# A change to a kernel

A Trainium2 kernel in Tile. Each change is traced through the code before it is run; then its result is given, and at the end why.

## The inputs

From the reference program:

~~~python
kernel_name = 'mk_seq_postln_d1_jaxref_r4_c45933'
_drawn_inputs = setup_inputs
def setup_inputs(seed: int=0):
    np.random.seed(seed)
    _w = jnp.asarray
    def _L0_attn_setup():
        import jax, jax.numpy as jnp
        import numpy as np
        K_FACTOR = 0.5
        key = jax.random.key(seed)
        k1, k2, k3, k4 = jax.random.split(key, 4)
        B, S, H, I = (1, 512, 1024, 2752)
        x = jax.random.normal(k1, (B, S, H), dtype=jnp.float32)
        w_gate = jax.random.normal(k2, (I, H), dtype=jnp.float32) * 0.02
        w_up = jax.random.normal(k3, (I, H), dtype=jnp.float32) * 0.02
        w_down = jax.random.normal(k4, (H, I), dtype=jnp.float32) * 0.02
        return {'x': x, 'w_gate': w_gate, 'w_up': w_up, 'w_down': w_down}
    _L0_attn_in = _L0_attn_setup()
    def _L0_ffn_setup():
        import jax, jax.numpy as jnp
        import numpy as np
        LORA_SCALING = 1.0 / 2.0
        def _qlora_linear(x, wq, A, B):
            w = jnp.tile(wq, (1, 4))
            base = x @ w.T
            lora = x @ A.T @ B.T
            return base + lora * LORA_SCALING
        key = jax.random.key(seed)
        ks = jax.random.split(key, 10)
        d, h, r = (1024, 2752, 2)
        return {'x': jax.random.normal(ks[0], (16, 1, d), dtype=jnp.float32), 'w1q': jax.random.normal(ks[1], (h, d // 4), dtype=jnp.float32) * 0.02, 'a1': jax.random.normal(ks[2], (r, d), dtype=jnp.float32) * 0.02, 'b1': jax.random.normal(ks[3], (h, r), dtype=jnp.float32) * 0.02, 'w3q': jax.random.normal(ks[4], (h, d // 4), dtype=jnp.float32) * 0.02, 'a3': jax.random.normal(ks[5], (r, d), dtype=jnp.float32) * 0.02, 'b3': jax.random.normal(ks[6], (h, r), dtype=jnp.float32) * 0.02, 'w2q': jax.random.normal(ks[7], (d, h // 4), dtype=jnp.float32) * 0.02, 'a2': jax.random.normal(ks[8], (r, h), dtype=jnp.float32) * 0.02, 'b2': jax.random.normal(ks[9], (d, r), dtype=jnp.float32) * 0.02}
    _L0_ffn_in = _L0_ffn_setup()
    _d = {'L0_attn_x': _L0_attn_in['x'], 'L0_attn_w_gate': _L0_attn_in['w_gate'], 'L0_attn_w_up': _L0_attn_in['w_up'], 'L0_attn_w_down': _L0_attn_in['w_down'], 'L0_ffn_w1q': _L0_ffn_in['w1q'], 'L0_ffn_a1': _L0_ffn_in['a1'], 'L0_ffn_b1': _L0_ffn_in['b1'], 'L0_ffn_w3q': _L0_ffn_in['w3q'], 'L0_ffn_a3': _L0_ffn_in['a3'], 'L0_ffn_b3': _L0_ffn_in['b3'], 'L0_ffn_w2q': _L0_ffn_in['w2q'], 'L0_ffn_a2': _L0_ffn_in['a2'], 'L0_ffn_b2': _L0_ffn_in['b2']}
    _x0 = _d['L0_attn_x']
    _d['L0_attn_x'] = jax.random.normal(jax.random.fold_in(jax.random.key(seed), 1), (2, 1024, 1024), dtype=_x0.dtype)
    del _x0
    return _d
def setup_inputs(seed=0):
    import zlib
    import numpy as np
    out = dict(_drawn_inputs(seed))
    spreads = {}
    factors = {'L0_ffn_a1': 8.0,
     'L0_ffn_b1': 8.0,
     'L0_ffn_a3': 8.0,
     'L0_ffn_b3': 8.0,
     'L0_ffn_a2': 8.0,
     'L0_ffn_b2': 8.0}
    for name, (base, spread) in spreads.items():
        noise = np.random.default_rng([zlib.crc32(name.encode()), seed]).standard_normal(out[name].shape)
        drawn = base * np.exp(spread * noise) if base else spread * noise
        out[name] = jnp.asarray(drawn.astype(out[name].dtype))
    for name, factor in factors.items():
        out[name] = (out[name] * factor).astype(out[name].dtype)
    return out
~~~

## The kernel

This version passes the check below.

~~~python
from contextlib import ExitStack
import concourse.bass as bass
import concourse.tile as tile
from concourse import mybir
from concourse.masks import make_identity
F = mybir.dt.float32
R = mybir.dt.float32r
I32 = mybir.dt.int32
BF = mybir.dt.bfloat16
U8 = mybir.dt.uint8
I8 = mybir.dt.int8
ALU = mybir.AluOpType
AF = mybir.ActivationFunctionType
PSUM = bass.MemoryType.PSUM
DRAM = bass.MemoryType.DRAM
P = 128
H = 1024
NI = 2752
KZ = NI // 2
KQ = NI // 4
KC = H // P
BW = 344
NB = NI // BW
NU = NB // 2
KH = KC // 2
CW = KH * BW
AHEAD = 3
LOADS = 5
DB = (512, 512, 512, 384, 384, 448)
GT = 4
NPR = GT // 2
EPS = 1e-5
NPASS = 6
AIM = 8.0
T0 = 0.7528
SLOPE = 0.000528
TKAT = (0, "g", 0)
CACHED = ("T1", "T2", "T3", "T4")
GATE = (("A11", "B11"), ("S2", "T2"), ("S3", "T3"), ("S1", "T1"), ("A12", "B21"), ("S4", "B22"), ("A22", "T4"))
G0 = ("B11", "B12", "B22", "B21")
UP = ("B11", "B21", "B12", "B22")
T_AT = ([("T1", "B12", "B11")], [("T2", "B22", "T1")], [("T3", "B22", "B12")], [], [], [], [("T4", "B21", "T2")])
LOV = ()
WDG = 0
WARM = 48
TAILC = ((0, 512), (512, 768), (768, 1024))
class Ring:
    def __init__(self, n, slots, dt):
        self.n, self.slots, self.dt = n, slots, dt
    def get(self):
        pool, tag, w = self.slots[0]
        self.slots = self.slots[1:] + self.slots[:1]
        return pool.tile([P, w], self.dt, tag=tag, name=self.n)
    def drop(self, pool):
        self.slots = [x for x in self.slots if x[0] is not pool]
class Kern:
    def __init__(self, tc, A, O):
        self.tc, self.nc, self.A, self.O = tc, tc.nc, A, O
        self.nt = A["xt"].shape[0]
        self.x_seen = False
        self.lasta = self.lastv = self.lastd = None
        self.cache, self.wd_d, self.wd_g, self.wst = {}, {}, {}, []
    def run(self):
        tc, nc = self.tc, self.nc
        nt = self.nt
        ng = nt // GT
        with ExitStack() as es:
            self.es = es
            self.const = es.enter_context(tc.tile_pool(name="const", bufs=1))
            self.dram = es.enter_context(tc.tile_pool(name="scr", bufs=1, space=DRAM))
            self.sm = es.enter_context(tc.tile_pool(name="sm", bufs=3))
            self.ident = self.const.tile([P, P], F, name="ident")
            make_identity(nc, self.ident)
            self.mhalf = self.const.tile([P, 1], F, name="mhalf")
            nc.gpsimd.memset(self.mhalf, -0.5)
            self.sp_d, self.mp_d = (
                [self.dram.tile([P, 2, NI], F, name=f"{n}{t}") for t in range(nt // 2)] for n in ("s_d", "m_d")
            )
            self.s_d, self.m_d = ([d[t // 2][:, t % 2] for t in range(nt)] for d in (self.sp_d, self.mp_d))
            self.k_d = [self.dram.tile([P, NI], U8, name=f"k_d{t}") for t in range(nt)]
            self.iota = self.const.tile([P, 8], F, name="iota")
            for i in range(8):
                nc.gpsimd.memset(self.iota[:, i : i + 1], 2.0 * i + 2.5)
            self.x_d = [self.dram.tile([P, H], F, name=f"x_d{t}") for t in range(nt)]
            tk_es, x_es, ev_es, dp_es = ExitStack(), ExitStack(), ExitStack(), ExitStack()
            self.tk = tk_es.enter_context(tc.tile_pool(name="tk", bufs=1, side="right"))
            self.xp = x_es.enter_context(tc.tile_pool(name="xp", bufs=1, side="right"))
            self.wp = es.enter_context(tc.tile_pool(name="wp", bufs=1))
            self.ev = ev_es.enter_context(tc.tile_pool(name="ev", bufs=1))
            self.wr = Ring("wr", [(self.wp, "wr%d" % i, CW) for i in range(3)], F)
            self.wh, self.wl = (Ring(n, [(self.wp, "%s%d" % (n, i), CW) for i in range(4)], R) for n in ("wh", "wl"))
            self.tw_d = {
                (u, b): [self.dram.tile([P, CW], F, name=f"tw{u}{b}{n}") for n in "hl"] for u in range(NU) for b in CACHED
            }
            self.q1, self.q2, self.x2 = [], [], {}
            ps_es = ExitStack()
            psa = ps_es.enter_context(tc.tile_pool(name="psa", bufs=1, space=PSUM))
            self.pair = lambda: psa.tile([P, 2, 512], F, tag="mm", bufs=4, name="mm")
            self.half = []
            self.tpb = self.tp_half
            warm = self.tpb()
            for i in range(WARM):
                nc.tensor.matmul(warm[:, i % 4, :], self.ident, self.ident, start=True, stop=True)
            self.gate_up()
            self.lasta = self.lastv = self.lastd = None
            ps_es.close()
            psb = es.enter_context(tc.tile_pool(name="psb", bufs=1, space=PSUM, reuse_waits="tile"))
            self.pair = lambda: psb.tile([P, 2, 512], F, tag="mm", bufs=3, name="mm")
            self.tpb = lambda: psb.tile([P, 4, P], F, tag="tp", bufs=2, name="tp")
            x_es.close()
            ev_es.close()
            self.wp2 = es.enter_context(tc.tile_pool(name="wp2", bufs=1, reuse_waits="tile"))
            self.dp = dp_es.enter_context(tc.tile_pool(name="dp", bufs=1, reuse_waits="tile"))
            self.dp2 = dp_es.enter_context(tc.tile_pool(name="dp2", bufs=1, reuse_waits="tile"))
            dp3_es = ExitStack()
            dp3 = dp3_es.enter_context(tc.tile_pool(name="dp3", bufs=1, side="right", reuse_waits="tile"))
            self.acc = Ring("acc", [(self.dp2, f"acc{i}", H) for i in range(5)] + [(dp3, f"acc{i}", H) for i in range(5, 8)], F)
            for r, n in ((self.wh, "wh"), (self.wl, "wl")):
                r.slots += [(self.wp2, n + "x", H), (self.dp2, n + "y", H)]
            list(self.d0)
            for g in range(1, ng - 1):
                list(self.down(g))
            list(self.tkg)
            self.acc.drop(dp3)
            dp3_es.close()
            tk_es.close()
            self.fp = es.enter_context(tc.tile_pool(name="fp", bufs=1, side="right", reuse_waits="tile"))
            self.ffn_consts()
            list(self.down(ng - 1, f1=2))
            self.dp_es, self.fp2 = dp_es, None
            for g in range(ng):
                self.ffn(g)
            self.flush()
    def item(self, load, prep, mm, a1, a2):
        load()
        self.q1.append((prep, mm, a2))
        while len(self.q1) > a1:
            self.advance()
    def advance(self):
        prep, mm, a2 = self.q1.pop(0)
        prep()
        self.q2.append(mm)
        while len(self.q2) > a2:
            self.q2.pop(0)()
    def flush(self):
        while self.q1:
            self.advance()
        while self.q2:
            self.q2.pop(0)()
    def split(self, hi, lo, raw, eng=None, pool=False):
        if pool:
            self.nc.gpsimd.tensor_scalar(hi, raw, 1.0, 0.0, ALU.mult, ALU.add)
        else:
            self.lasta = self.nc.scalar.copy(hi, raw)
        (eng or self.nc.gpsimd).tensor_tensor(lo, raw, hi.bitcast(F), ALU.subtract)
    def tp_half(self):
        if not self.half:
            ps = self.pair()
            self.half = [ps[:, j].rearrange("p (a b) -> p a b", a=4) for j in range(2)]
        return self.half.pop(0)
    def x_raw(self, g):
        nc, V = self.nc, self.nc.vector
        t2 = self.tk.tile([P, NI], F, tag="a2", name="xt")
        for p in range(NPR):
            raw = self.tk.tile([P, NI], F, tag=("a1", "a3")[p], name="xr")
            a = [raw[:, i * KH * P : (i + 1) * KH * P] for i in range(5)] + [t2[:, p * KH * P : (p + 1) * KH * P]]
            self.xfull[p] = raw
            self.xraw[p] = dict(zip(("A11", "A12", "A21", "A22", "S1", "S2"), a))
        for h in range(1 if g else 2):
            for p in range(NPR):
                for j in range(2):
                    k0, k1 = (0, KC) if g else (h * KH, h * KH + KH)
                    o = self.xfull[p][:, j * H + k0 * P : j * H + k1 * P]
                    nc.sync.dma_start(o.rearrange("p (a b) -> p a b", b=P), self.A["xt"][g * GT + 2 * p + j][:, k0:k1, :])
            if h == 0:
                yield
    def x_slot(self, op):
        V, sub = self.nc.vector, ALU.subtract
        for p in range(NPR):
            r = self.xraw[p]
            if op == "S2":
                V.tensor_tensor(r["S1"], r["A21"], r["A22"], ALU.add)
                V.tensor_tensor(r["S2"], r["S1"], r["A11"], sub)
            elif op == "S3":
                V.tensor_tensor(r["S1"], r["A11"], r["A21"], sub)
            elif op == "S4":
                V.tensor_tensor(r["S2"], r["A12"], r["S2"], sub)
            src = r.get(op, r[{"S3": "S1", "S4": "S2"}.get(op, "S1")])
            hl = [self.xp.tile([P, KH, P], R, tag=f"{n}{op}{p}", name="x" + n) for n in "hl"]
            self.split(*(x.rearrange("p a b -> p (a b)") for x in hl), src, V)
            self.xs[p, op] = hl
    def form(self, i):
        g, u, w, k = self.steps[i]
        return 0 if w == "u" or g + u == 0 else 2 if g == 0 else 1
    def w_load(self, i):
        nc = self.nc
        g, u, w, k = self.steps[i]
        f = self.form(i)
        b = GATE[k][1] if f else (G0 if w == "g" else UP)[k]
        W = self.A["wg" if w == "g" else "wu"]
        def load(q):
            r = self.wr.get()
            k0, n0 = (int(q[1]) - 1) * KH, int(q[2]) - 1
            self.lastd = nc.sync.dma_start(r.rearrange("p (a b) -> p a b", a=KH), W[2 * u + n0][:, k0 : k0 + KH, :])
            return r
        if f == 2:
            if k == 0:
                self.wb = {q: load(q) for q in G0}
            self.wraw.append(self.wb)
        elif f and u == 0 and b in CACHED:
            r = self.wr.get()
            self.lastd = nc.sync.dma_start(r, self.tw_d[u, b][0])
            self.wraw.append(r)
        elif f and b in CACHED:
            self.wraw.append(None)
        else:
            self.wraw.append(load(b))
    def w_prep(self, i):
        nc, V = self.nc, self.nc.vector
        g, u, w, k = self.steps[i]
        f = self.form(i)
        b = GATE[k][1] if f else (G0 if w == "g" else UP)[k]
        raw = self.wraw.pop(0)
        hl = self.wh.get(), self.wl.get()
        self.wq.append(hl)
        if raw is None:
            for x, d in zip(hl, self.tw_d[u, b]):
                nc.sync.dma_start(x.bitcast(F), d)
            return
        if g + u == 0 and w == "g":
            self.b0[b] = raw
        if f == 2:
            if k == 0:
                tt = [self.tk.tile([P, 2, CW], F, tag=t, name="tw") for t in ("a0", "a1")]
                self.tt = {f"T{j + 1}": tt[j // 2][:, j % 2] for j in range(4)}
            for o, x, y in T_AT[k]:
                V.tensor_tensor(self.tt[o], raw[x], raw.get(y, self.tt.get(y)), ALU.subtract)
            raw = raw.get(b, self.tt.get(b))
        self.split(*hl, raw, V if i == 0 else nc.gpsimd)
        if g + u == 0 and w == "g" and k:
            if k == 1:
                tt = [self.tk.tile([P, 2, CW], F, tag=t, name="tw") for t in ("a0", "a1")]
                self.tt = {f"T{j + 1}": tt[j // 2][:, j % 2] for j in range(4)}
            for o, x, y in ((), T_AT[0], T_AT[1] + T_AT[2], T_AT[6])[k]:
                V.tensor_tensor(self.tt[o], self.b0[x], self.b0.get(y, self.tt.get(y)), ALU.subtract)
        if (g, u, w, k) == (0, 0, "u", 3):
            for o in CACHED:
                nc.sync.dma_start(self.tw_d[0, o][0], self.tt[o])
        if f == 2 and b in CACHED:
            for x, d in zip(hl, self.tw_d[u, b]):
                nc.sync.dma_start(d, x.bitcast(F))
    def gate_up(self):
        nc, V = self.nc, self.nc.vector
        ng = self.nt // GT
        self.steps = [(g, u, w, k) for g in range(ng) for u in range(NU) for w in "gu" for k in range(7 if w == "g" and g + u else 4)]
        self.xfull, self.tkg, self.xs, self.xraw, self.wraw, self.wq, self.li, self.wi = {}, None, {}, {}, [], [], 0, 0
        cc, self.b0 = {}, {}
        pss = {}
        xg = self.x_raw(0)
        next(xg)
        for i, (g, u, w, k) in enumerate(self.steps):
            while self.li < min(i + LOADS + 1, len(self.steps)):
                self.w_load(self.li)
                if self.li == 0:
                    list(xg)
                self.li += 1
            while self.wi < min(i + AHEAD + 1, len(self.steps)):
                j = self.steps[self.wi]
                if j[:2] == (0, 0):
                    for op in {("g", 0): ("A11", "A21"), ("g", 1): ("A12", "A22"), ("u", 1): ("S2",), ("u", 2): ("S1", "S3"), ("u", 3): ("S4",)}.get(j[2:], ()):
                        self.x_slot(op)
                self.w_prep(self.wi)
                self.wi += 1
            wh, wl = (x.rearrange("p (a b) -> p a b", a=KH) for x in self.wq.pop(0))
            if self.form(i):
                a = GATE[k][0]
                ps = self.pair()[:, :, :BW]
                self.products([(ps[:, p], self.xs[p, a]) for p in range(NPR)], wh, wl, True, True)
                self.post((g, u), k, ps, cc)
            else:
                first = w == "g"
                h = int((G0 if first else UP)[k][1]) - 1
                n = int((G0 if first else UP)[k][2]) - 1
                st, sp = (k < 2, k > 1) if first else (h == 0, h == 1)
                if st:
                    ps = [self.pair()[:, :, :BW] for j in range(2)]
                    pss[n] = ps
                ps = pss[n]
                for j in range(2):
                    self.products([(ps[j][:, p], self.xs[p, f"A{j + 1}{h + 1}"]) for p in range(NPR)], wh, wl, st, sp)
                if sp:
                    (self.up if w == "u" else self.gate)((g, u), n, ps, cc)
            if (u, w) == (NU - 1, "u") and g + 1 < ng:
                for op in (("S2", "S1", "S3", "S4"), (), ("A11", "A21"), ("A12", "A22"))[k]:
                    if op == "S2":
                        list(self.x_raw(g + 1))
                    with self.behind():
                        self.x_slot(op)
            if g and (u, w, k) == TKAT:
                self.tkg = self.topk(g - 1)
            if self.tkg:
                next(self.tkg, None)
            if (g, u, w, k) == (ng - 1, NU - 1, "u", 1):
                self.et = [self.tk.tile([P, NI], d, tag=f"a{j}", name=n) for j, (n, d) in enumerate((("em", F), ("eh", R), ("el", R)))]
                self.d0 = self.down(0, early=3)
                next(self.d0)
    def products(self, outs, wh, wl, start, stop):
        ops = [(o, x[:, q], wh[:, q]) for o, xs in outs for q in range(KH) for x in xs]
        ops += [(o, xs[0][:, q], wl[:, q]) for o, xs in outs for q in range(KH)]
        m = len(outs) * 2 * KH
        for n, (o, l, r) in enumerate(ops):
            self.nc.tensor.matmul(
                o, l, r, start=start and n < m and n % (2 * KH) == 0, stop=stop and n >= m and (n - m) % KH == KH - 1
            )
    def post(self, un, k, x, cc):
        nc, V = self.nc, self.nc.vector
        g, u = un
        if k == 0:
            cc[un] = [self.ev.tile([P, NPR, 2, BW], F, tag=f"cc{t}", bufs=2, name=f"cc{t}") for t in range(2)]
        c = cc[un]
        c11, c12, c21, c22 = (c[i // 2][:, :, i % 2] for i in range(4))
        if k == 0:
            nc.scalar.copy(c11, x)
        elif k == 1:
            self.lastv = V.tensor_tensor(c12, x, c11, ALU.add)
        elif k == 2:
            self.lastv = V.tensor_tensor(c21, x, c12, ALU.add)
        elif k == 3:
            self.lastv = V.tensor_tensor(c12, x, c12, ALU.add)
            self.lastv = V.tensor_tensor(c22, x, c21, ALU.add)
        elif k == 4:
            self.lastv = V.tensor_tensor(c11, x, c11, ALU.add)
        elif k == 5:
            self.lastv = V.tensor_tensor(c12, x, c12, ALU.add)
        else:
            self.lastv = V.tensor_tensor(c21, x, c21, ALU.add)
        if k > 4:
            t = c[k - 5].rearrange("p a b n -> p a (b n)")
            nc.scalar.activation(t, t, AF.Silu)
            self.put(self.sp_d, un, k - 5, c[k - 5])
    def put(self, d, un, t, c):
        g, u = un
        for p in range(NPR):
            self.nc.sync.dma_start(
                d[g * NPR + p][:, t, 2 * u * BW : 2 * (u + 1) * BW], c[:, p].rearrange("p b n -> p (b n)")
            )
    def gate(self, un, b, ps, cc):
        if b:
            cc[un] = [self.ev.tile([P, NPR, 2, BW], F, tag=f"cc{t}", bufs=2, name=f"cc{t}") for t in range(2)]
        for t in range(2):
            self.nc.scalar.activation(cc[un][t][:, :, b], ps[t], AF.Silu)
            if b == 0:
                self.put(self.sp_d, un, t, cc[un][t])
    def up(self, un, b, ps, cc):
        if b == 0:
            self.mt = [self.ev.tile([P, NPR, 2, BW], F, tag=f"cc{t}", bufs=2, name=f"mt{t}") for t in range(2)]
        for t in range(2):
            self.lastv = self.nc.vector.tensor_tensor(self.mt[t][:, :, b], ps[t], cc[un][t][:, :, b], ALU.mult)
            if b:
                self.put(self.mp_d, un, t, self.mt[t])
    def behind(self):
        es = ExitStack()
        for i in (self.lastv, self.lasta):
            if i is not None:
                es.enter_context(self.tc.issue_after(i.ins))
        return es
    def topk(self, g, nact=3):
        nc, tk, sm = self.nc, self.tk, self.sm
        V = nc.vector
        tiles = range(g * GT, (g + 1) * GT)
        row = lambda n, dt=F, bufs=2: sm.tile([P, GT], dt, tag="k" + n, bufs=bufs, name=n)
        pair = lambda n: sm.tile([P, 2, GT], F, tag="k" + n, bufs=2, name=n)
        av = []
        ku = tk.tile([P, GT, NI], U8, tag="ku", name="ku")
        kv = [ku[:, j] for j in range(GT)]
        b = ku.rearrange("p a n -> p (a n)").bitcast(F)
        jk = tk.tile([P, NI], U8, tag="jk", name="jk")
        asum, d = row("asum"), row("d")
        lo, hi, cur = pair("lo"), pair("hi"), pair("cur")
        for j in range(GT + 1):
            if j:
                yield
            for t in (range(2 * j, 2 * j + 2) if j < 2 else ()):
                a = tk.tile([P, NI], F, tag=f"a{t}", name="a")
                for q in range(4):
                    sl = slice(q * KQ, (q + 1) * KQ)
                    nc.sync.dma_start(a[:, sl], self.s_d[tiles[t]][:, sl])
                av.append(a)
            if j:
                with self.behind():
                    nc.scalar.activation(av[j - 1], av[j - 1], AF.Abs, accum_out=asum[:, j - 1 : j])
        yield
        V.memset(lo[:, 0], 0.0)
        V.memset(lo[:, 1], float(-NI))
        V.memset(hi[:, 1], float(NI))
        for q in (slice(0, GT - 1), slice(GT - 1, GT)):
            V.tensor_scalar(hi[:, 0, q], asum[:, q], 8.0 / NI, None, ALU.mult)
            V.tensor_scalar(cur[:, 0, q], asum[:, q], T0 / NI, None, ALU.mult)
            V.tensor_scalar(d[:, q], asum[:, q], SLOPE / (2 * NI), None, ALU.mult)
        for p in range(NPASS):
            for j in range(nact):
                m = nact + j
                if j:
                    yield
                with self.behind():
                    t, s = cur[:, 0, j : j + 1], cur[:, 1, j : j + 1]
                    nc.scalar.activation(jk.bitcast(I8), av[j], AF.Sign, bias=t, scale=-1.0, accum_out=s)
                    if m < GT:
                        t, s = cur[:, 0, m : m + 1], cur[:, 1, m : m + 1]
                        V.tensor_scalar(kv[0], av[m], t, None, ALU.is_lt, ALU.add, accum_out=s)
                        V.tensor_scalar(s, s, 2.0, float(-NI), ALU.mult, ALU.add)
            if nact < 3:
                yield
            yield
            up, dn = (sm.tile([P, 2, GT], I32, tag="k" + n, bufs=2, name=n) for n in ("up", "dn"))
            for q in range(2):
                V.tensor_scalar(up[:, q], cur[:, 1], 0.0, None, ALU.is_gt)
                V.tensor_scalar(dn[:, q], cur[:, 1], 0.0, None, ALU.is_le)
            V.copy_predicated(hi, up, cur)
            V.copy_predicated(lo, dn, cur)
            if p == NPASS - 1:
                break
            nxt = pair("cur")
            t = nxt[:, 0]
            if p < 2:
                V.scalar_tensor_tensor(t, cur[:, 1], AIM, d, ALU.subtract, ALU.mult)
                V.tensor_tensor(t, cur[:, 0], t, ALU.subtract)
                V.tensor_tensor(t, t, lo[:, 0], ALU.max)
                V.tensor_tensor(t, t, hi[:, 0], ALU.min)
            else:
                num, df = row("num"), pair("df")
                V.tensor_scalar(num, lo[:, 1], -1.0, AIM, ALU.mult, ALU.add)
                V.tensor_tensor(df, hi, lo, ALU.subtract)
                V.reciprocal(df[:, 1], df[:, 1])
                V.tensor_tensor(num, num, df[:, 1], ALU.mult)
                V.scalar_tensor_tensor(num, num, 1.0, df[:, 0], ALU.min, ALU.mult)
                V.tensor_tensor(t, num, lo[:, 0], ALU.add)
            cur = nxt
        top = sm.tile([P, GT, 8], F, tag="ktop", bufs=2, name="top")
        for j in range(GT):
            if j:
                yield
            with self.behind():
                V.scalar_tensor_tensor(b, av[j], hi[:, 0, j : j + 1], av[j], ALU.is_lt, ALU.mult)
            yield
            with self.behind():
                V.max(top[:, j], b)
        df = sm.tile([P, GT, 8], F, tag="kdf8", bufs=2, name="df8")
        thr, cnt = row("thr"), row("cnt")
        V.tensor_tensor(
            df, self.iota[:, None, :].to_broadcast([P, GT, 8]),
            hi[:, 1, :, None].to_broadcast([P, GT, 8]), ALU.subtract,
        )
        V.tensor_tensor(df, df, df, ALU.mult)
        V.scalar_tensor_tensor(df, df, 1.0, top, ALU.is_lt, ALU.mult)
        V.tensor_reduce(thr, df, mybir.AxisListType.X, ALU.add)
        for j in range(GT):
            yield
            with self.behind():
                V.tensor_scalar(
                    kv[j], av[j], thr[:, j : j + 1], None, ALU.is_ge, ALU.add, accum_out=cnt[:, j : j + 1]
                )
        yield
        bad, fl, ft = row("bad"), sm.tile([P, 32], F, tag="kfl", bufs=1, name="fl"), sm.tile([P, 32], F, tag="kft", bufs=1, name="ft")
        V.tensor_scalar(bad, cnt, float(NI - KZ), None, ALU.not_equal)
        V.memset(fl, 0.0)
        V.tensor_reduce(fl[:, 0:1], bad, mybir.AxisListType.X, ALU.max)
        V.transpose(ft, fl)
        fr, f4 = sm.tile([P, 1], F, tag="kfr", bufs=1, name="fr"), sm.tile([1, 4], F, tag="kf4", bufs=1, name="f4")
        V.tensor_reduce(fr, ft, mybir.AxisListType.X, ALU.max)
        for q in range(4):
            V.tensor_copy(f4[0:1, q : q + 1], fr[32 * q : 32 * q + 1, :])
        fi = sm.tile([1, 1], I32, tag="kfi", bufs=1, name="fi")
        V.tensor_reduce(fi, f4, mybir.AxisListType.X, ALU.max)
        cand, x, c1 = (sm.tile([P, 1], dt, tag="k" + n, bufs=1, name=n) for n, dt in (("cand", F), ("x", I32), ("c1", F)))
        bit, half = (sm.tile([P, 1], dt, tag="k" + n, bufs=1, name=n) for n, dt in (("bit", F), ("half", I32)))
        with self.tc.tile_critical():
            r = V.value_load(fi[0:1, 0:1])
            with V.If(r != 0):
                for j in range(GT):
                    self.exact(av[j], kv[j], av[j - 1] if j else b, cand, x, c1, bit, half)
        self.lastd = self.lastv = self.lasta = None
        for j, t in enumerate(tiles):
            yield
            with self.tc.issue_after(self.lastd.ins) if self.lastd is not None else ExitStack():
                nc.sync.dma_start(self.k_d[t], kv[j])
    def exact(self, a, kp, b, v, x, c, bit, half):
        V = self.nc.vector
        def do(f, *q, **k):
            f(*q, **k)
            V.drain()
        do(V.memset, v, 2.0)
        do(V.memset, bit, 2.0 ** 30)
        with V.Fori(0, 30):
            do(V.tensor_scalar, kp, a, v, None, ALU.is_lt, ALU.add, accum_out=c)
            do(V.tensor_scalar, x, c, float(KZ), bit, ALU.is_ge, ALU.mult)
            do(V.tensor_scalar, half, bit, 0.5, None, ALU.mult)
            do(V.tensor_tensor, x, x, half, ALU.bitwise_xor)
            do(V.tensor_tensor, v.bitcast(I32), v.bitcast(I32), x, ALU.bitwise_xor)
            do(V.tensor_scalar, bit, bit, 0.5, None, ALU.mult)
        do(V.tensor_scalar, kp, a, v, None, ALU.is_lt, ALU.add, accum_out=c)
        do(V.tensor_scalar, x, c, float(KZ), None, ALU.is_ge)
        do(V.tensor_tensor, v.bitcast(I32), v.bitcast(I32), x, ALU.bitwise_xor)
        do(V.tensor_scalar, kp, a, v, None, ALU.is_lt, ALU.add, accum_out=c)
        do(V.tensor_scalar, c, c, -1.0, float(KZ), ALU.mult, ALU.add)
        do(V.tensor_scalar, b, a, v, None, ALU.is_equal)
        do(V.tensor_tensor_scan, b, b, b, 0.0, ALU.add, ALU.bypass)
        do(V.tensor_scalar, b, b, c, None, ALU.is_gt)
        do(V.scalar_tensor_tensor, b, a, v, b, ALU.is_equal, ALU.mult)
        do(V.scalar_tensor_tensor, kp, a, v, b, ALU.is_gt, ALU.add)
    def layernorm(self, x, act=False, dst=None):
        nc, sm = self.nc, self.sm
        V = nc.vector
        n = 4 if dst is not None else 2
        bn = sm.tile([P, n, 6], F, tag="bn%d" % n, name="bn")
        for j in range(n):
            V.bn_stats(bn[:, j, :], x[:, j * H // n : (j + 1) * H // n])
        mv = sm.tile([P, 2], F, tag="mv", name="mv")
        V.bn_aggr(mv, bn.rearrange("p a b -> p (a b)"))
        ve = sm.tile([P, 1], F, tag="ve", name="ve")
        V.tensor_scalar(ve, mv[:, 1:2], EPS, None, ALU.add)
        y = sm.tile([P, 1], F, tag="y", name="y")
        nc.gpsimd.tensor_tensor(y, ve, self.mhalf, ALU.pow)
        z = sm.tile([P, 1], F, tag="z", name="z")
        V.tensor_scalar(z, y, y, ve, ALU.mult, ALU.mult)
        V.tensor_scalar(z, z, -0.5, 1.5, ALU.mult, ALU.add)
        V.tensor_tensor(y, y, z, ALU.mult)
        if act or dst is not None:
            V.tensor_scalar(z, mv[:, 0:1], -1.0, y, ALU.mult, ALU.mult)
        if act:
            nc.scalar.activation(x, x, AF.Identity, bias=z, scale=y)
        elif dst is not None:
            V.tensor_scalar(x[:, 512:], x[:, 512:], mv[:, 0:1], y, ALU.subtract, ALU.mult)
            nc.scalar.dma_start(dst[:, 512:], x[:, 512:])
            nc.scalar.activation(x[:, :512], x[:, :512], AF.Identity, bias=z, scale=y)
            nc.sync.dma_start(dst[:, :512], x[:, :512])
        else:
            V.tensor_scalar(x, x, mv[:, 0:1], y, ALU.subtract, ALU.mult)
    def weight(self, loads, n, eng=None, pool=False):
        wr = self.wr.get()
        for rows, cols, src in loads:
            dst = wr[rows, cols]
            if len(src.shape) == 3:
                dst = dst.rearrange("p (a b) -> p a b", a=src.shape[1])
            self.nc.sync.dma_start(dst, src)
        wh, wl = self.wh.get(), self.wl.get()
        self.split(wh[:, :n], wl[:, :n], wr[:, :n], eng, pool)
        return wh, wl
    def down(self, g, f1=None, early=0):
        n = 0
        for ib in range(len(DB)):
            if f1 is not None:
                self.f1_tiles(0, ib - f1)
            ws = []
            for t in range(g * GT, (g + 1) * GT):
                st = {"e": n} if n < early else {}
                load = lambda: self.down_load(st, ib, t, n)
                prep = lambda st=st, ib=ib: self.down_prep(st, ib)
                mm = lambda st=st, ib=ib, t=t, ws=ws: self.down_mm(st, ib, t, ws)
                if n < early:
                    load()
                    prep()
                    self.q2.append(mm)
                    if n == early - 1:
                        yield
                        self.down_w(g, ib, ws)
                        for _ in range(0):
                            self.q2.pop(0)()
                else:
                    self.item(lambda: (load(), self.down_w(g, ib, ws)), prep, mm, 2, 3)
                n += 1
                if g == 0 and n == 6:
                    self.tkg = self.topk(self.nt // GT - 1, 2)
                if n > 5 or g:
                    next(self.tkg, None)
        if f1 is not None:
            self.f1_tiles(0, len(DB) - f1)
        yield
    def f1_tiles(self, t0, i):
        if 0 <= i - 1 < GT:
            self.f1_tile2(t0 + i - 1)
        if 0 <= i < GT:
            self.f1_tile(t0 + i)
    def down_w(self, g, ib, ws):
        if ws:
            return
        nc, wd = self.nc, self.A["wd"]
        i0, w = sum(DB[:ib]), DB[ib]
        while self.wst:
            with self.tc.issue_after(self.lastd.ins) if self.lastd is not None else ExitStack():
                for x, d in self.wst.pop(0):
                    nc.sync.dma_start(d, x.bitcast(F))
        for r0 in range(i0, i0 + w, P):
            if r0 in self.wd_d and g > self.wd_g[r0]:
                hl = self.wh.get()[:, :H], self.wl.get()[:, :H]
                for x, d in zip(hl, self.wd_d[r0]):
                    nc.sync.dma_start(x.bitcast(F), d)
                ws.append(hl)
                continue
            full = r0 + P <= i0 + w
            rows = [(slice(0, P), wd[r0 : r0 + P, :])] if full else [(slice(q, q + 64), wd[r0 : r0 + 64, :]) for q in (0, 64)]
            wh, wl = self.weight([(p, slice(0, H), x) for p, x in rows], H, None, g < 2 and r0 == i0)
            hl = wh[:, :H], wl[:, :H]
            ws.append(hl)
            if g != WDG or (r0 // P) % 2:
                continue
            self.wd_g[r0] = g
            self.wd_d[r0] = [self.dram.tile([P, H], F, name=f"wd{r0}{n}") for n in "hl"]
            self.wst.append(list(zip(hl, self.wd_d[r0])))
    def down_load(self, st, ib, t, n):
        nc = self.nc
        i0, w = sum(DB[:ib]), DB[ib]
        x, e = n % 4 > 2, st.get("e")
        if e is not None:
            em = self.et[0]
            m, ub = em[:, e * 512 : (e + 1) * 512], em[:, 1536 + e * 256 : 1792 + e * 256].bitcast(BF)
            u = em[:, 2304 + e * 128 : 2432 + e * 128].bitcast(U8)
        else:
            m = (self.dp2 if x else self.dp).tile([P, 512], F, tag="m", bufs=1 if x else 3, name="m")
            u = self.dp.tile([P, 512], U8, tag="u", bufs=2, name="u")
            ub = self.dp.tile([P, 512], BF, tag="ub", bufs=1, name="ub")
        self.lastd = nc.sync.dma_start(m[:, :w], self.m_d[t][:, i0 : i0 + w])
        nc.sync.dma_start(u[:, :w], self.k_d[t][:, i0 : i0 + w])
        nc.scalar.copy(ub[:, :w], u[:, :w])
        nc.gpsimd.tensor_tensor(m[:, :w], m[:, :w], ub[:, :w], ALU.mult)
        st["m"] = m
        if w % P:
            cm = self.dp2.tile([P, P], R, tag="cm", bufs=2, name="cm")
            self.split(cm[:, 0:64], cm[:, 64:128], m[:, w - 64 : w], pool=True)
            st["cm"] = cm
    def down_prep(self, st, ib):
        nc = self.nc
        dp = None if "e" in st else self.dp
        m, w = st["m"], DB[ib]
        nf = w // P
        tp = self.tpb()
        if "e" in st:
            e = st["e"] * 512
            mh, ml = (x[:, e : e + 512].rearrange("p (a b) -> p a b", a=4) for x in self.et[1:])
        else:
            mh = dp.tile([P, 4, P], R, tag="mh", bufs=4, name="mh")
            ml = dp.tile([P, 4, P], R, tag="ml", bufs=4, name="ml")
        nk = nf
        for c in range(nf):
            nc.tensor.transpose(tp[:, c, :], m[:, c * P : (c + 1) * P], self.ident)
        if w % P:
            nc.tensor.transpose(tp[:, nf, :], st["cm"].bitcast(F), self.ident)
            nk += 1
        self.lasta = nc.scalar.copy(mh[:, :nk], tp[:, :nk])
        self.lastv = nc.vector.tensor_tensor(ml[:, :nf], tp[:, :nf], mh[:, :nf].bitcast(F), ALU.subtract)
        st["m"] = mh, ml
    def run_ops(self, ops, out, tail=False):
        nc = self.nc
        if tail:
            for c0, c1 in TAILC:
                ps = self.pair()[:, 0, : c1 - c0]
                for i, (a, b) in enumerate(ops):
                    nc.tensor.matmul(ps, a, b[:, c0:c1], start=i == 0, stop=i == len(ops) - 1)
                nc.vector.tensor_tensor(out[:, c0:c1], out[:, c0:c1], ps, ALU.add)
            return
        ps = self.pair()
        for i, (a, b) in enumerate(ops):
            for h in range(2):
                nc.tensor.matmul(
                    ps[:, h], a, b[:, h * 512 : (h + 1) * 512], start=i == 0, stop=i == len(ops) - 1
                )
        nc.vector.tensor_tensor(out, out, ps.rearrange("p a b -> p (a b)"), ALU.add)
    def down_mm(self, st, ib, t, ws):
        mh, ml = st["m"]
        if ib == 0:
            acc = self.acc.get()
            with self.tc.issue_after(self.lastd.ins) if self.lastd is not None else ExitStack():
                self.nc.sync.dma_start(acc, self.A["x"][t * P : (t + 1) * P, :])
            self.x2[t] = acc
        ops = []
        for c, (wh, wl) in enumerate(ws):
            if c == DB[ib] // P:
                ops += [(mh[:, c, :], wh), (mh[:, c, :], wl)]
            else:
                ops += [(mh[:, c, :], wh), (mh[:, c, :], wl), (ml[:, c, :], wh)]
        acc = self.x2[t]
        self.run_ops(ops, acc)
        if ib == len(DB) - 1:
            self.layernorm(acc, t >= GT)
            self.nc.sync.dma_start(self.x_d[t], acc)
    def ffn_consts(self):
        nc, fp = self.nc, self.fp
        A = self.A
        self.br = fp.tile([P, NI], R, name="br")
        for b in range(NB):
            bs = slice(b * BW, (b + 1) * BW)
            sv = fp.tile([P, 2, BW], F, tag="sv", bufs=2, name="braw")
            raw, lo = sv[:, 0], sv[:, 1].bitcast(R)
            nc.gpsimd.memset(raw, 0.0)
            for w, n in ((0, "b1t"), (32, "b3t")):
                for i in range(3):
                    nc.sync.dma_start(raw[w + 2 * i : w + 2 * i + 2, :], A[n][:, bs])
            self.split(self.br[:, bs], lo, raw)
            for w in (0, 32):
                nc.sync.dma_start(self.br[w + 2 : w + 4, bs].bitcast(F), lo[w + 2 : w + 4, :].bitcast(F))
        self.abc = fp.tile([P, 4, H], F, name="abc")
        for i in range(4):
            nc.sync.dma_start(
                self.abc[:, i, :], A[("a1", "a3")[i // 2]][i % 2 : i % 2 + 1, :].partition_broadcast(P)
            )
        self.fst, self.c2 = {}, False
    def ffn_consts2(self):
        nc, fp2, A = self.nc, self.fp2, self.A
        self.c2 = True
        self.c2h = fp2.tile([P, H], R, name="c2h")
        self.c2l = fp2.tile([P, H], R, name="c2l")
        raw = self.wr.get()
        nc.gpsimd.memset(raw[96:P, :H], 0.0)
        nc.sync.dma_start(raw[0:48, :H], A["w2t"][640:688, :])
        nc.sync.dma_start(raw[48:96, :H], A["w2t"][640:688, :])
        for i in range(2):
            nc.sync.dma_start(raw[96 + 2 * i : 98 + 2 * i, :H], A["b2t"])
        self.split(self.c2h, self.c2l, raw[:, :H])
    def ffn(self, g):
        tiles = [t for t in range(g * GT, (g + 1) * GT) if t < self.nt]
        for b in range(NB):
            ws = []
            if tiles[-1] + 1 < self.nt:
                if b % 2 == 0:
                    if b:
                        self.f1_tile2(tiles[-1] + b // 2)
                    self.f1_tile(tiles[-1] + 1 + b // 2)
            for t in tiles:
                self.item(
                    lambda: self.f1_prep(b, ws),
                    lambda: None,
                    lambda st=self.fst[t], b=b, ws=ws: self.f1_mm(st, b, ws),
                    2, 2,
                )
        if tiles[-1] + 1 < self.nt:
            self.f1_tile2(tiles[-1] + GT)
        ws = []
        for t in tiles:
            self.item(
                lambda: self.f2_w(ws),
                lambda t=t: self.f2_prep(self.fst[t], t),
                lambda st=self.fst[t], t=t, ws=ws: self.f2_mm(st, t, ws),
                2, 1,
            )
    def cached(self, key, wh, wl, raw, src):
        nc = self.nc
        if key in self.cache:
            for w, d in zip((wh, wl), self.cache[key]):
                nc.sync.dma_start(w.bitcast(F), d)
            return
        wr = raw()
        nc.sync.dma_start(wr, src)
        self.split(wh, wl, wr, self.nc.vector if key[0] == "w3" or key in (("w2", 1), ("w2", 3)) else None)
        if self.nt > GT:
            self.cache_put(key, wh, wl)
    def cache_put(self, key, wh, wl):
        self.cache[key] = [
            self.dram.tile(list(w.shape), F, name="wc_%s%d_%d" % (*key, i)) for i, w in enumerate((wh, wl))
        ]
        for w, d in zip((wh, wl), self.cache[key]):
            self.nc.sync.dma_start(d, w.bitcast(F))
    def f1_prep(self, b, ws):
        nc, fp = self.nc, self.fp
        bs = slice(b * BW, (b + 1) * BW)
        if not ws:
            for n in ("w1", "w3"):
                wr = lambda: self.wr.get()[:, : 2 * BW].rearrange("p (a b) -> p a b", a=2)
                wh = fp.tile([P, 2, BW], R, tag="wh", bufs=4, name="wh")
                wl = fp.tile([P, 2, BW], R, tag="wl", bufs=4, name="wl")
                self.cached((n, b), wh, wl, wr, self.A[n][b])
                ws.append((wh, wl))
            ab = fp.tile([P, 2, BW], F, tag="sv", bufs=2, name="ab")
            for r in range(2):
                nc.sync.dma_start(ab[:, r, :], self.A["a2"][r : r + 1, bs].partition_broadcast(P))
            ws.append(ab)
    def f1_tile(self, t):
        nc, fp, sm = self.nc, self.fp, self.sm
        V, G = nc.vector, nc.gpsimd
        st = self.fst[t] = {}
        x2 = fp.tile([P, H], F, tag="x2a", bufs=2, name="x2a")
        nc.sync.dma_start(x2, self.x_d[t])
        d = sm.tile([P, 4], F, tag="d", name="d")
        f = fp.tile([P, 2 * P], F, tag="fold", bufs=1, name="fold")
        for i in range(4):
            if t > GT:
                pr = self.fp2.tile([P, H], F, tag="pr", bufs=2, name="pr")
                V.tensor_tensor(pr, x2, self.abc[:, i, :], ALU.mult)
                nc.scalar.activation(pr, pr, AF.Copy, scale=0.5, accum_out=d[:, i : i + 1])
                continue
            jk = f.bitcast(U8)
            V.scalar_tensor_tensor(
                jk, x2, 0.5, self.abc[:, i, :], ALU.mult, ALU.mult, accum_out=d[:, i : i + 1]
            )
        G.tensor_tensor(f, x2[:, 0:256], x2[:, 256:512], ALU.add)
        G.tensor_tensor(f, f, x2[:, 512:768], ALU.add)
        G.tensor_tensor(f, f, x2[:, 768:1024], ALU.add)
        dr = sm.tile([P, 4], R, tag="dr", name="dr")
        V.tensor_copy(dr, d)
        tl = fp.tile([P, P + 6], F, tag="tl", bufs=1, name="tl")
        G.memset(tl, 0.0)
        d2 = d.rearrange("p (w r) -> p w r", w=2)
        dr2 = dr.bitcast(F).rearrange("p (w r) -> p w r", w=2)
        for w in range(2):
            q = 38 * w
            V.tensor_copy(tl[:, q : q + 2], dr2[:, w])
            V.tensor_copy(tl[:, q + 2 : q + 4], dr2[:, w])
            V.tensor_tensor(tl[:, q + 4 : q + 6], d2[:, w], dr2[:, w], ALU.subtract)
        st["f"] = f, tl
    def f1_tile2(self, t):
        nc, fp, st = self.nc, self.fp, self.fst[t]
        V = nc.vector
        f, tl = st["f"]
        tp = self.tpb()
        for c in range(2):
            nc.tensor.transpose(tp[:, c, :], f[:, c * P : (c + 1) * P], self.ident)
        for w in range(2):
            nc.tensor.transpose(tp[:, 2 + w, :], tl[:, 6 * w : 6 * w + P], self.ident)
        fh = fp.tile([P, 4, P], R, tag="fh", bufs=6, name="fh")
        fl = fp.tile([P, 2, P], R, tag="fl", bufs=6, name="fl")
        nc.scalar.copy(fh, tp)
        V.tensor_tensor(fl, tp[:, 0:2, :], fh[:, 0:2, :].bitcast(F), ALU.subtract)
        st["f"] = fh, fl
    def f1_mm(self, st, b, ws):
        nc, fp = self.nc, self.fp
        V, G = nc.vector, nc.gpsimd
        bs = slice(b * BW, (b + 1) * BW)
        fh, fl = st["f"]
        ab = ws[2]
        if self.fp2 is None:
            for r in (self.wh, self.wl):
                r.drop(self.dp2)
            self.dp_es.close()
            self.fp2 = self.es.enter_context(self.tc.tile_pool(name="fp2", bufs=1, reuse_waits="tile"))
        if b == 2 and not self.c2:
            self.ffn_consts2()
        if b == 0:
            st["hf"] = self.fp2.tile([P, 688], F, tag="hf", bufs=5, name="hf")
            st["part"] = self.sm.tile([P, 2, NB], F, tag="part", bufs=6, name="part")
        hf, part = st["hf"], st["part"]
        pp = self.pair()
        ps = [pp[:, w, :BW] for w in range(2)]
        for w in range(2):
            o = ps[w]
            wh, wl = ws[w]
            for c in range(2):
                nc.tensor.matmul(o, fh[:, c, :], wh[:, c, :], start=c == 0, stop=False)
                nc.tensor.matmul(o, fh[:, c, :], wl[:, c, :], start=False, stop=False)
                nc.tensor.matmul(o, fl[:, c, :], wh[:, c, :], start=False, stop=False)
            nc.tensor.matmul(o, fh[:, 2 + w, :], self.br[:, bs], start=False, stop=True)
        hs = slice((b % 2) * BW, (b % 2 + 1) * BW)
        gt = hf[:, hs] if b < 2 else self.fp2.tile([P, BW], F, tag="gt", bufs=3, name="gt")
        nc.scalar.activation(gt, ps[0], AF.Silu)
        V.tensor_tensor(gt, gt, ps[1], ALU.mult)
        pa = self.fp2.tile([P, H], F, tag="pr", bufs=2, name="pa")[:, : 2 * BW].rearrange("p (r n) -> p r n", r=2)
        V.tensor_tensor(pa, gt[:, None, :].to_broadcast([P, 2, BW]), ab, ALU.mult)
        for r in range(2):
            nc.scalar.activation(pa[:, r], pa[:, r], AF.Copy, scale=0.5, accum_out=part[:, r, b : b + 1])
        if b >= 2:
            G.tensor_tensor(hf[:, hs], hf[:, hs], gt, ALU.add)
    def f2_w(self, ws):
        if not ws:
            for c in range(5):
                wr = lambda: self.wr.get()[:, :H]
                wh, wl = self.wh.get()[:, :H], self.wl.get()[:, :H]
                self.cached(("w2", c), wh, wl, wr, self.A["w2t"][c * P : (c + 1) * P, :])
                ws.append((wh, wl))
    def f2_prep(self, st, t):
        nc, sm = self.nc, self.sm
        V, G = nc.vector, nc.gpsimd
        hf, part = st["hf"], st["part"]
        x2 = self.fp2.tile([P, H], F, tag="x2", bufs=2, name="x2")
        nc.sync.dma_start(x2, self.x_d[t])
        self.x2[t] = x2
        d = sm.tile([P, 2], F, tag="e", name="e")
        V.tensor_reduce(d, part, mybir.AxisListType.X, ALU.add)
        cm = self.fp2.tile([P, P], R, tag="cm", bufs=1, name="cm")
        G.memset(cm[:, 96:P].bitcast(F), 0.0)
        G.tensor_copy(cm[:, 0:48], hf[:, 640:688])
        G.tensor_tensor(cm[:, 48:96], hf[:, 640:688], cm[:, 0:48].bitcast(F), ALU.subtract)
        V.tensor_copy(cm[:, 96:98], d)
        V.tensor_tensor(cm[:, 98:100], d, cm[:, 96:98].bitcast(F), ALU.subtract)
        hh = self.fp2.tile([P, 6, P], R, tag="hh", bufs=2, name="hh")
        hl = self.fp2.tile([P, 5, P], R, tag="hl", bufs=2, name="hl")
        for q in range(2):
            tp = self.tpb()
            n = 4 if q == 0 else 1
            for c in range(n):
                k = q * 4 + c
                nc.tensor.transpose(tp[:, c, :], hf[:, k * P : (k + 1) * P], self.ident)
            ks = slice(q * 4, q * 4 + n)
            nc.scalar.copy(hh[:, ks, :], tp[:, :n, :])
            V.tensor_tensor(hl[:, ks, :], tp[:, :n, :], hh[:, ks, :].bitcast(F), ALU.subtract)
            if q == 1:
                nc.tensor.transpose(tp[:, 1, :], cm.bitcast(F), self.ident)
                nc.scalar.copy(hh[:, 5, :], tp[:, 1, :])
        st["h"] = hh, hl
    def f2_mm(self, st, t, ws):
        hh, hl = st["h"]
        x2 = self.x2[t]
        ops = []
        for c, (wh, wl) in enumerate(ws):
            ops += [(hh[:, c, :], wh), (hh[:, c, :], wl), (hl[:, c, :], wh)]
        ops += [(hh[:, 5, :], self.c2h), (hh[:, 5, :], self.c2l)]
        last = t == self.nt - 1
        dst = self.O["out"][t * P : (t + 1) * P, :]
        self.run_ops(ops, x2, last)
        self.layernorm(x2, not last, dst if last else None)
        if not last:
            self.nc.sync.dma_start(dst, x2)
def layouts(L0_attn_x, L0_attn_w_gate, L0_attn_w_up, L0_attn_w_down, L0_ffn_w1q, L0_ffn_a1,
            L0_ffn_b1, L0_ffn_w3q, L0_ffn_a3, L0_ffn_b3, L0_ffn_w2q, L0_ffn_a2, L0_ffn_b2):
    import numpy as np
    c = lambda a: np.ascontiguousarray(np.asarray(a))
    x = c(L0_attn_x).reshape(-1, H)
    nt = x.shape[0] // P
    blk = lambda w, kc: c(c(w).T.reshape(kc, P, NB, BW).transpose(2, 1, 0, 3))
    return {
        "x": x,
        "xt": c(x.reshape(nt, P, KC, P).transpose(0, 3, 2, 1)),
        "wg": blk(L0_attn_w_gate, KC),
        "wu": blk(L0_attn_w_up, KC),
        "wd": c(c(L0_attn_w_down).T),
        "w1": blk(L0_ffn_w1q, 2),
        "w3": blk(L0_ffn_w3q, 2),
        "w2t": c(c(L0_ffn_w2q).T),
        "a1": c(L0_ffn_a1),
        "a3": c(L0_ffn_a3),
        "a2": c(L0_ffn_a2),
        "b1t": c(c(L0_ffn_b1).T),
        "b3t": c(c(L0_ffn_b3).T),
        "b2t": c(c(L0_ffn_b2).T),
    }
def kernel(**inputs):
    import concourse.bacc as bacc
    from concourse.bass_utils import run_bass_kernel_spmd
    arrays = layouts(**inputs)
    nc = bacc.Bacc("TRN2", target_bir_lowering=False, num_devices=1)
    A = {
        k: nc.dram_tensor(k, list(a.shape), mybir.dt.from_np(a.dtype), kind="ExternalInput").ap()
        for k, a in arrays.items()
    }
    shape = inputs["L0_attn_x"].shape
    O = {"out": nc.dram_tensor("out", list(arrays["x"].shape), F, kind="ExternalOutput").ap()}
    with tile.TileContext(nc, schedule_with_timeline_sim=True) as tc:
        Kern(tc, A, O).run()
    r = run_bass_kernel_spmd(nc, [arrays], core_ids=[0])
    return r.results[0]["out"].reshape(shape)
~~~

## The check

Each version is built for the chip and then run in the instruction-level simulator with its race detector on. The run must end, and the outputs must be finite and agree with the reference within bounds. A version can fail by a data race, a semaphore race, a deadlock, NaN or inf, wrong values, a read of memory that it has not written, or a refusal by the build. The simulator fills memory that was never written with NaN and refuses most reads of bytes that still belong to an earlier tile. Tile gives a tile its slot at its first write; tiles of one tag take their slots in the order in which the code first writes them, while other ready work may be reordered; a deadlock over slots is found when the kernel is built. The race detector takes semaphore waits and drains, with what follows from them, as order. Queue order serves between TensorE's matmuls and transposes, except in the row-tile case below; on another engine it does not order a compute instruction's write after an earlier compute instruction's read, whatever the distance. It also counts as data races, when nothing orders them, two engines on one PSUM bank and 32-partition quadrant, reads included; two matmuls from different row tiles of one tiling mode into one bank and quadrant; and two Pool instructions in which different Q7 cores both read or both write the same 16 partitions, the cores being counted from each operand's start partition. A wait on an engine's compute instruction covers its earlier compute instructions. Most reads of SBUF or PSUM bytes last written under another tensor's name are refused, padding included.

## Change 1, to the kernel above

~~~diff
--- before.py
+++ after.py
@@ -42,6 +42,7 @@
 T_AT = ([("T1", "B12", "B11")], [("T2", "B22", "T1")], [("T3", "B22", "B12")], [], [], [], [("T4", "B21", "T2")])
 LOV = ()
 WDG = 0
+XAT = {("g", 2): ("S2",), ("g", 4): ("S1", "S3"), ("g", 6): ("S4",), ("u", 2): ("A11", "A21"), ("u", 3): ("A12", "A22")}
 WARM = 48
 TAILC = ((0, 512), (512, 768), (768, 1024))
 class Ring:
@@ -267,7 +268,7 @@
             while self.wi < min(i + AHEAD + 1, len(self.steps)):
                 j = self.steps[self.wi]
                 if j[:2] == (0, 0):
-                    for op in {("g", 0): ("A11", "A21"), ("g", 1): ("A12", "A22"), ("u", 1): ("S2",), ("u", 2): ("S1", "S3"), ("u", 3): ("S4",)}.get(j[2:], ()):
+                    for op in {("g", 0): ("A11", "A21"), ("g", 1): ("A12", "A22")}.get(j[2:], ()):
                         self.x_slot(op)
                 self.w_prep(self.wi)
                 self.wi += 1
@@ -290,16 +291,21 @@
                     self.products([(ps[j][:, p], self.xs[p, f"A{j + 1}{h + 1}"]) for p in range(NPR)], wh, wl, st, sp)
                 if sp:
                     (self.up if w == "u" else self.gate)((g, u), n, ps, cc)
-            if (u, w) == (NU - 1, "u") and g + 1 < ng:
-                for op in (("S2", "S1", "S3", "S4"), (), ("A11", "A21"), ("A12", "A22"))[k]:
-                    if op == "S2":
-                        list(self.x_raw(g + 1))
+            if g + u == 0 and w == "u" and k:
+                with self.behind():
+                    for op in (("S2",), ("S1", "S3"), ("S4",))[k - 1]:
+                        self.x_slot(op)
+            if u == NU - 1 and g + 1 < ng:
+                if (w, k) == ("g", 0):
+                    list(self.x_raw(g + 1))
+                for op in XAT.get((w, k), ()):
                     with self.behind():
                         self.x_slot(op)
             if g and (u, w, k) == TKAT:
                 self.tkg = self.topk(g - 1)
-            if self.tkg:
-                next(self.tkg, None)
+            for _ in range(2 if w == "u" and k % 2 == 0 else 1):
+                if self.tkg:
+                    next(self.tkg, None)
             if (g, u, w, k) == (ng - 1, NU - 1, "u", 1):
                 self.et = [self.tk.tile([P, NI], d, tag=f"a{j}", name=n) for j, (n, d) in enumerate((("em", F), ("eh", R), ("el", R)))]
                 self.d0 = self.down(0, early=3)
~~~

### Trace

**1. The hunks.**
- Hunk 1 adds the table `XAT`, keyed by (w, k), naming operand slots.
- Hunk 2 removes S2, S1/S3 and S4 of group 0 from the prep-ahead loop (pool `xp`, tags `h/l{op}{p}`; raw data in `tk` tags `a1`, `a3`, `a2`).
- Hunk 3a writes those slots after the matmuls of steps (0,0,u,1..3).
- Hunk 3b moves `x_raw(g + 1)` (tags `a2`, `a1`, `a3`, all bufs=1) from (3,u,0) to (3,g,0) and spreads the `x_slot` calls by `XAT`.
- Hunk 3c advances `self.tkg` twice at up steps with even k (`tk` tags `a0`..`a3`, `ku`, `jk`).

**2. Step numbers.** nt=16, ng=4, NB=8, NU=4. Group 0: u=0 has gate i=0..3 and up i=4..7. u=1 has gate 8..14 and up 15..18. u=2 has gate 19..25 and up 26..29. u=3 has gate 30..36 and up 37..40. Forms: 0 for (0,0) and for all up steps, 2 for the other gate steps of g=0, 1 for gate steps of g≥1.

**3. Hunk 3a: are the S slots written before their first read?** S2 is now written at the end of i=5, S1 and S3 at i=6, S4 at i=7. The first readers by `GATE` are S2 at i=9, S3 at i=10, S1 at i=11 and S4 at i=13. `xs` is read only in `products`, so every key exists in time.

The formula order is unchanged. "S2" writes `r["S1"]`, then `r["S2"]`. "S1" splits `r["S1"]` before "S3" overwrites it. "S4" follows.

**4. Do these later reads delay a slot that something earlier needs?** The raw tile `xr` (tag `a1`, p=0) is now last read at the end of i=7: `V.tensor_tensor(r["S2"], r["A12"], r["S2"], sub)`. Tag `a1` is also used by `tt = [self.tk.tile([P, 2, CW], F, tag=t, name="tw") for t in ("a0", "a1")]`.
- The first set is made in `w_prep(1)`. `tt[0]` (`a0`) holds T1 and T2. `tt[1]` (`a1`) holds T3 and T4.
- T3 is first written in `w_prep(2)` through `T_AT[1] + T_AT[2]`. With AHEAD=3 this is traced at i=0.
- That write waits for the release of `xr` p=0, which needs the "S4" ops.

In the passing code "S4" came at wi=7, traced at i=4, which is also after the T3 write. So the passing kernel already depends on Tile scheduling later-traced work ahead of the blocked T3 write. The question is whether the new version closes a cycle.

**5. Old dependencies of the S ops.** They sat outside `behind()`. They needed only the x loads and fresh `xp` tags, so they could be scheduled early and `xr` was released early.

**6. New dependencies.** The ops now run under `self.behind()`, which enters `issue_after` for `lastv` and `lasta`.
- `lastv` is set in `post` and `up`. For the up steps, `UP = ("B11", "B21", "B12", "B22")` gives h=0,1,0,1, so `up` runs at k=1 (i=5, b=0) and k=3 (i=7, b=1).
- At i=5 and i=6, `lastv` is the `mt[1]` multiply of i=5. At i=7 it is the multiply of i=7.
- `lasta` at i=5 is the split copy of `w_prep(8)`, at i=6 that of `w_prep(9)`, at i=7 that of `w_prep(10)`.
- So the DVE ops of S2 follow the matmuls of i=5, and those of S4 follow the matmuls of i=7. The ScalarE copies of S2 follow the copy in `w_prep(8)`.

**7. Do those matmuls depend on T3?** They need the weights of steps 0..7, which come through the 3-slot raw ring `wr`.
- Loads 0..7 take wr0,1,2,0,1,2,0,1.
- `G0` gives load 0 = B11 (wr0), load 1 = B12 (wr1), load 2 = B22 (wr2), load 3 = B21 (wr0).
- `self.b0[b] = raw` keeps these tiles for the T ops: T1=B12−B11, T2=B22−T1, T3=B22−B12, T4=B21−T2.
- A tile is released only after all its accessors. B12 (wr1) is read by T3, B22 (wr2) by T3, and B21 (wr0) by T4.
- Load 4 (up k=0) needs wr1, so it waits for B12's release and therefore for the T3 op.
- Load 5 (up k=1) needs wr2, so it also waits for T3.

**8. The cycle.**
- T3 write needs slot `a1`, held by `xr` p=0.
- The release of `xr` needs the S2 op `V.tensor_tensor(r["S1"], r["A21"], r["A22"], ALU.add)`, which reads and writes it.
- That op is on VectorE and carries an edge to `lastv`, the multiply `V.tensor_tensor(self.mt[t][:, :, b], ps[t], ...)` of i=5.
- That multiply reads `pss[0]`, accumulated by the matmuls of steps 4 and 5.
- Step 4's `wh`/`wl` come from the split of load 4.
- Load 4 needs slot wr1, held by B12 until the T3 op runs.

**9. Can anything break the cycle?**
- The order on tag `a1` is fixed by first write. `xr` is first written by the DMA in `next(xg)` before the loop, so it takes the slot ahead of `tw`.
- `tk` has `bufs=1`, and neither tile passes another `bufs`.
- The ring is `for i in range(3)` in `wp`, `bufs=1`. `get` rotates, so the fifth call returns `wr1` again.
- `self.b0.get(y, ...)` for T3 has x=B22 and y=B12, both raw ring tiles, so the read is real.
- `lastv` is not None at i=5. `sp` is `h == 1`, true for B21, and `up` runs before the new block. The `x_slot` subtractions are issued with `V`, the same engine as `lastv`.

No reordering of ready work can satisfy all these edges. In the passing code the edge from the S ops to `lastv` did not exist for group 0, which is why it built.

**10. Hunk 3b, briefly.** `x_raw(1)` at i=30 takes `a1` after the u=3 `tt` was created in `w_prep(30)` at i=27.
- T3 of u=3 is written in `w_prep(32)` at i=29, ahead of the `xr` DMA at i=30, so `tw` takes `a1` first.
- T4 is written at i=33 and read by its split, with no dependence on new x data.
- The `XAT` slots are replaced after their last reads: S2 read at k=1, replaced at k=2. S3 and S1 read at k=2 and 3, replaced at k=4. S4 read at k=5, replaced at k=6. A11/A21 have h=0 at u2 and are replaced after it. A12/A22 are replaced after u3.

These orders hold.

**11. Hunk 3c, briefly.** `topk` starts at (0,g,0), and each u block now gives 7+6=13 advances. Before (3,g,0) that makes 39, plus none at that step ahead of `x_raw`.

Yields in `topk`: 4+1, then 6×3=18, then 3+4=7, then 4, then 1, for 35 in all. The 36th advance traces the exact block, the last reader of `av`. This falls within 39, so `a1`..`a3` have all their readers traced before `x_raw`. The stores read only `ku`.

**12. Weighing.** Steps 10 and 11 close. Step 8 is a slot cycle in the first eight steps, and it holds on every schedule provided `issue_after` is a binding edge. The build should find it before any instruction runs, so no race or value fault is reached. The forecast is a deadlock over slots `a1` and `wr1`.

Verdict before the run: it deadlocks (chance of passing: 7 in 100).

### Result

The version deadlocked.

~~~text
DeadlockException: Deadlock detected!
Tile fl_6006 (needed by I-6009, InstMemset from kernel.py::472) is waiting for a slot of tag 'kfl' of pool 'sm' (bufs=1); all of that tag's slots are held by fl_3719.
Tile lo_6902 (needed by I-7093, InstMemset from kernel.py::399) is waiting for a slot of tag 'klo' of pool 'sm' (bufs=2); all of that tag's slots are held by lo_2328, lo_4615.
Tile hi_6903 (needed by I-7095, InstMemset from kernel.py::401) is waiting for a slot of tag 'khi' of pool 'sm' (bufs=2); all of that tag's slots are held by hi_2329, hi_4616.
Tile wr_242 (needed by I-243, InstDMACopy from kernel.py::205) is waiting for a slot of tag 'wr1' of pool 'wp' (bufs=1); all of that tag's slots are held by wr_236.
Tile wr_244 (needed by I-245, InstDMACopy from kernel.py::205) is waiting for a slot of tag 'wr2' of pool 'wp' (bufs=1); all of that tag's slots are held by wr_238.
Tile xr_1783 (needed by I-1786, InstDMACopy from kernel.py::175) is waiting for a slot of tag 'a3' of pool 'tk' (bufs=1); all of that tag's slots are held by xr_225.
Tile tw_287 (needed by I-294, InstTensorTensor from kernel.py::246) is waiting for a slot of tag 'a1' of pool 'tk' (bufs=1); all of that tag's slots are held by xr_224.
Tile wr_350 (needed by I-351, InstDMACopy from kernel.py::205) is waiting for a slot of tag 'wr0' of pool 'wp' (bufs=1); all of that tag's slots are held by wr_240.
If the tiles on a line above must be live at the same time, raise bufs= for their tag or give some of them another tag.
  line 950, in kernel: with tile.TileContext(nc, schedule_with_timeline_sim=True) as tc:
~~~

## Trying a fix

Step 8 found this cycle. `tw_287` waits for `a1`, held by `xr_224`; `wr_242` and `wr_244` wait for `wr1` and `wr2`, held by `wr_236` and `wr_238`. The repair must remove group 0's `behind()` edge, the only link that the change added.

~~~diff
--- before.py
+++ after.py
@@ -293,7 +293,6 @@
                     (self.up if w == "u" else self.gate)((g, u), n, ps, cc)
             if g + u == 0 and w == "u" and k:
-                with self.behind():
-                    for op in (("S2",), ("S1", "S3"), ("S4",))[k - 1]:
-                        self.x_slot(op)
+                for op in (("S2",), ("S1", "S3"), ("S4",))[k - 1]:
+                    self.x_slot(op)
             if u == NU - 1 and g + 1 < ng:
                 if (w, k) == ("g", 0):
~~~

Group 0's S ops then need only the x loads and fresh `xp` slots, so both `xr` tiles can be released, T3 gets `a1`, and loads 4 and 5 follow. The new place in the code still precedes every reader. The remaining risk is the early `x_raw(1)`, whose `a1` waits for T4's split, and the faster `topk`; T4 needs nothing from the new x, and the 36 advances fit in 39. A hidden second fault seems unlikely. Chance of passing: 85 in 100.

The patched version passed the check.

The run confirms that the stall is gone and that nothing behind it fails; the patched version was not run on a chip. The patch cures the fault and gives up only group 0's wait behind `lastv` and `lasta`. "the only link that the change added" is false: `behind()` adds two edges. "must remove" is too strong: by the code another tag for `tt[1]`, such as `ku`, unused before group 1, would also open this cycle.

## Why change 1 failed

A tile frees its slot only after all its accessors. So an order edge that puts a tile's last readers behind later work also puts the next tile in its slot behind that work. If the work needs a slot that the next tile's first write keeps occupied, no order exists. The rule comes from the message and the code.

In the passing kernel the same tags were shared, but group 0's S ops stood outside `behind()` and could run early.

On a chip. The build stops while the instructions are being ordered, so no program exists and nothing reaches a chip.

The trace in hindsight. Step 8 decided it, built on steps 6 and 7, and the message confirms the waits, the one on `wr0` included, which step 7 tied to T4.

Step 12 rested on `issue_after` being a binding edge; both results agree with that. The patched version keeps the `XAT` placement and the doubled `topk` advance, so both build and run in the simulator, with `tw` still on `a1` ahead of `x_raw(1)` as step 10 has it. Step 11's 39 advances hold by the code, but its "35 in all" is false: 35 yields come before the exact block, and the loop that stores `k_d` has four more. The 36th advance still traces the exact block, so the conclusion about `av` stands.

To carry over. When a change delays a tile's last readers behind later instructions, with `issue_after` or any other order edge, list the tiles that wait for its slot and the slots that stay occupied until they are written. Then check whether the instruction now placed first depends on one of those slots.
